# A change to a kernel

A Trainium2 kernel in raw Bass. Each change is traced through the code before it is run; then its result is given, and at the end why.

## The inputs

The reference program's inputs, by name, type and shape:

~~~text
x: float32 [16, 256, 256]
ctx_1024: float32 [16, 77, 256]
mask_Bx1xSxS2_bf1: bool [16, 1, 256, 77]
L0_attn_w_Q: float32 [256, 256]
L0_attn_w_K: float32 [256, 256]
L0_attn_w_V: float32 [256, 256]
L0_xattn_Wq: float32 [256, 256]
L0_xattn_bq: float32 [256]
L0_xattn_Wk: float32 [256, 256]
L0_xattn_bk: float32 [256]
L0_xattn_Wv: float32 [256, 256]
L0_xattn_bv: float32 [256]
L0_xattn_Wo: float32 [256, 256]
L0_xattn_bo: float32 [256]
L0_ffn_router_DE: float32 [256, 8]
L0_ffn_w1_eDF: float32 [8, 256, 704]
L0_ffn_w3_eDF: float32 [8, 256, 704]
L0_ffn_w2_eFD: float32 [8, 704, 256]
L0_ffn_ws1_DF: float32 [256, 704]
L0_ffn_ws3_DF: float32 [256, 704]
L0_ffn_ws2_FD: float32 [704, 256]
~~~

## The kernel

This version passes the check below. Parts that the changes do not touch are left out, as marked.

~~~python
import numpy as np
import concourse.bass as bass
from concourse import mybir
from contextlib import ExitStack
F32 = mybir.dt.float32
F16 = mybir.dt.float16
BF16 = mybir.dt.bfloat16
I32 = mybir.dt.int32
U32 = mybir.dt.uint32
U8 = mybir.dt.uint8
ALU = mybir.AluOpType
ACT = mybir.ActivationFunctionType
AX = mybir.AxisListType
NB, S, D = 16, 256, 256
SC = 77
SCP = 80
H, HD = 16, 16
P = 128
TT = S // P
KD = D // P
NE, F = 8, 704
FT = -(-F // P)
FR = F - (FT - 1) * P
NTOK = NB * S
EPS = 1e-5
SCALE = float(HD) ** -0.5
NEG = 1e9
HP = 2 * HD * 1
KM = 3 * HD
KX = KM + 1
W1 = KD * F
W2 = FT * D
EW = 2 * W1 + W2
NSLOT = (NTOK + NE * (P - 1)) // P
FH = F // 2
PAD_ROW = NTOK
def frow(ft):
    return P if ft < FT - 1 else FR
A, B, C, E, D_ = range(5)
LAST = NB + D_
def live(stage, i):
    return 0 <= i - stage < NB
class Batch:
    def __init__(self, stage, j, i):
        self.stage, self.j, self.i = stage, j, i
        self.c = i - stage
        self.par, self.b = self.c % 2, 2 * j + self.c
    def n(self, per, more):
        return self.j * (2 * per) + (per * self.c + more)
    def half(self, per, more):
        return self.j * per + (per * (self.c // 2) + more)
def before_iteration(per, j, i):
    if isinstance(j, int):
        return sum(n * min(max(i - stage, 0), NB) for stage, n in per.items())
    return j * (2 * sum(per.values())) + sum(n * (i - stage) for stage, n in per.items())
class Uses:
    def __init__(self, order, but=()):
        self.order = [u for u in order if u[1] not in but]
        self.per = {s: sum(u[0] == s for u in self.order) for s, _ in self.order}
    def before(self, batch, name):
        at = self.order.index((batch.stage, name))
        here = sum(not isinstance(batch.j, int) or live(s, batch.i) for s, _ in self.order[:at])
        return before_iteration(self.per, batch.j, batch.i) + here
    def after(self, batch, name):
        return self.before(batch, name) + 1
RING = 4
SLOTS_AHEAD = RING + 2
class Slot:
    def __init__(self, j, c):
        self.j, self.c, self.ring = j, c, c % RING
        self.s = j * RING + c
    def of(self, more):
        return Slot(self.j, self.c + more)
    def reads(self, more=0):
        return self.j * 16 + 16 * (self.c // RING + more)
    @property
    def exists(self):
        return not isinstance(self.s, int) or 0 <= self.s < NSLOT
def over_slots(eng, step):
    rounds = (NSLOT - 1 - SLOTS_AHEAD) // RING
    for s in range(SLOTS_AHEAD):
        step(Slot(0, s))
    with eng.Fori(0, rounds) as j:
        for c in range(RING):
            step(Slot(j, c + SLOTS_AHEAD))
    for s in range(SLOTS_AHEAD + rounds * RING, NSLOT + 1):
        step(Slot(0, s))
def at_least(eng, sem, value):
    if isinstance(value, int) and value <= 0:
        return
    eng.wait_ge(sem, value)
def decoder_layer(nc, x, ctx, mask, wq, wk, wv, xq, xbq, xk, xbk, xv, xbv, xo, xbo,
                  router, w1, w3, w2, s1, s3, s2, out):
    es = ExitStack()
    with es:
        def sem(name):
            return es.enter_context(nc.semaphore(name))
        TOTAL = 52800
        ALL = es.enter_context(nc.sbuf_tensor("ALL", [P, TOTAL], F32))
        BANKS = es.enter_context(nc.psum_tensor("BANKS", [P, 8, 512], F32))
        top = {"at": 0}
        def part(shape, dt=F32):
            per = int(np.prod(shape[1:]))
            size = {F32: 4, I32: 4, U32: 4, F16: 2, BF16: 2, U8: 1}[dt]
            words = -(-per * size // 32) * 8
            v = ALL[0:shape[0], top["at"]:top["at"] + words]
            top["at"] += words
            assert top["at"] <= TOTAL, top["at"]
            if dt != F32:
                v = v.bitcast(dt)
            v = v[:, 0:per]
            if len(shape) == 2:
                return v
            names = "abcd"[:len(shape) - 1]
            return v.rearrange(f"p ({' '.join(names)}) -> p {' '.join(names)}",
                               **{n: s for n, s in zip(names, shape[1:])})
        ident = part([P, P])
        identb = part([P, P], BF16)
        below = part([P, P], BF16)
        onesb = part([P, P], BF16)
        base = part([P, NE])
        e4096 = part([P, NE])
        erow = part([P, NE])
        slot_e = part([1, 64], I32)
        slot_i = part([1, 64], I32)
        consts_end = top["at"]
        experts = ALL[:, consts_end:consts_end + NE * EW]
        EARLY = 2
        top["at"] = consts_end + NE * EW
        G = part([P, RING, 2 * D])
        gT = part([P, 2, KD, P])
        th2 = part([P, F])
        u2 = part([P, F])
        mid2 = part([P, F])
        midT = part([P, FT, P])
        y2 = part([P, RING, D])
        idt = part([P, RING], I32)
        top["at"] = consts_end + EARLY * EW
        Wq, Wk, Wv = (part([P, KD, D]) for _ in range(3))
        Xq, Xk, Xv, Xo = (part([P, KD, D]) for _ in range(4))
        Wr = part([P, KD, NE])
# ... lines 142 to 147 left out
        R = part([P, 2, TT, 2 * D])
# ... lines 149 to 182 left out
        pr, prm, posf = part([P, TT, NE]), part([P, TT, NE]), part([P, TT])
        posi, toki = part([P, 2, TT], I32), part([P, 2, TT], I32)
        tokf = part([P, TT])
        one_tok, one_tok2 = part([P, 1]), part([P, 1])
        thd, ud = part([P, 2, S]), part([P, 2, S])
        mid = part([P, FT, S])
        fill = part([P, NTOK * (NE + 1) // P], I32)
        zrow = part([P, 2 * D // P])
        cnt, cnti, tiles = part([1, NE]), part([1, NE], I32), part([1, NE])
        cum = part([1, NE])
        srow, acc, accb = part([1, 64]), part([1, 2, 64]), part([1, 2, 64])
        qk_d = nc.dram_tensor("qk_parts", [4, D, S], F16, kind="Internal").ap()
        q2_d = nc.dram_tensor("q2_parts", [2, D, S], F16, kind="Internal").ap()
        k2_d = nc.dram_tensor("k2_parts", [2, D, SCP], F16, kind="Internal").ap()
        rows_d = nc.dram_tensor("token_rows", [NTOK + 1, 2 * D], F32, kind="Internal").ap()
        list_d = nc.dram_tensor("token_list", [NTOK * (NE + 1), 1], I32, kind="Internal").ap()
        loaded = sem("weights_loaded")
        loaded2 = sem("bias_loaded")
        early = sem("early_experts_loaded")
        late = sem("late_experts_loaded")
        consts = sem("constants_made")
        chain_c = sem("constants_chain")
        dram_init = sem("dram_initialised")
        x_in = [sem(f"x_loaded{i}") for i in range(2)]
        ln_v = [sem(f"ln{i}_variance") for i in range(3)]
        ln_r = [sem(f"ln{i}_rstd") for i in range(3)]
        ln_e = [sem(f"ln{i}_pool") for i in range(3)]
        ln_x = [sem(f"ln{i}_normed") for i in range(3)]
        a_full, a_free, a_hi = sem("a_bank_full"), sem("a_bank_free"), sem("a_high_parts")
        m_full, m_free, m_hi = sem("m_bank_full"), sem("m_bank_free"), sem("m_high_parts")
        a_wr, a_rd = sem("a_parts_written"), sem("a_stacks_built")
        k_wr, k_rd, k_hi = sem("k2_parts_written"), sem("k2_stack_built"), sem("k2_high_parts")
        c_in = [sem(f"context_loaded{i}") for i in range(2)]
        c_wr, c_rd = sem("c_parts_written"), sem("c_stacks_built")
        sm_full = [sem(f"max_bank{i}_full") for i in range(2)]
# ... lines 218 to 225 left out
        pos_ready = sem("positions_ready")
        listed = [sem(f"tokens_listed{i}") for i in range(2)]
        ff_full = [sem(f"ff_bank{i}_full") for i in range(2)]
        ff_free = [sem(f"ff_bank{i}_free") for i in range(2)]
        ff_tanh = sem("ff_tanh")
        rows_out = [sem(f"rows_written{i}") for i in range(2)]
        dve = sem("vector_chain")
        table = sem("slot_table_ready")
        id_in = [sem(f"slot_ids_loaded{i}") for i in range(RING)]
        g_in = [sem(f"slot_rows_gathered{i}") for i in range(RING)]
        y_out = [sem(f"slot_rows_scattered{i}") for i in range(RING)]
        gt_full, gt_free = sem("slot_xT_full"), sem("slot_xT_free")
        h1_full, h3_full = sem("slot_h1_full"), sem("slot_h3_full")
# ... lines 239 to 242 left out
        M_ORDER = [(B, "maxT"), (C, "maxT"), (B, "O0"), (B, "O1"), (B, "T0"), (B, "T1"), (B, "xT"), (B, "q")]
        A_ORDER = [(E, "out"), (E, "xT"), (E, "route"), (E, "rank"),
                   (A, "xT"), (A, "q"), (A, "k"), (A, "v"), (B, "ctxT"), (B, "k2"), (B, "v2"),
                   (C, "P0"), (C, "P1"), (B, "mean"), (C, "T0"), (C, "T1"), (C, "attnT")]
        M_FREE, M_FULL = Uses(M_ORDER), Uses(M_ORDER, ("O0", "O1"))
        A_FREE, A_FULL = Uses(A_ORDER), Uses(A_ORDER, ("P0", "P1"))
        X = Uses([(B, n) for n in range(8)] + [(C, n) for n in range(4)])
        bankA, bankM = BANKS[:, 5, :], BANKS[:, 4, :]
        CONSTS = 1
        A_WR, A_RD, K_WR, K_RD, C_WR, C_RD = (16 * n for n in (4, 12, 2, 6, 2, 6))
        def plain_wait(eng, sem_, value):
            if isinstance(value, int):
                at_least(eng, sem_, value)
                return
            with eng.register() as r:
                eng.reg_mov(r, value)
                eng.wait_ge(consts, CONSTS)
                eng.wait_ge(sem_, r)
        def split(ap, n):
            return ap.rearrange("p (n s) -> p n s", n=n)
        class Chain:
            def __init__(self, eng, start):
                self.eng, self.start, self.k = eng, start, 0
            def __call__(self, ins, before_plain=False):
                self.k += 1
                ins.then_inc(dve, 1)
                if before_plain:
                    plain_wait(self.eng, dve, self.start + self.k)
                else:
                    self.eng.wait_ge(dve, self.start + self.k)
        LINKS = {A: 2, B: 9, C: 6, E: 15, D_: 7}
        def over_iterations(eng, body):
            for i in range(6):
                body(0, i)
            with eng.Fori(3, NB // 2) as j:
                for i in range(2):
                    body(j, i)
            for i in range(NB, LAST):
                body(0, i)
        class Iteration:
            def __init__(self, j, i):
                self.j, self.i = j, i
            def __call__(self, stage, step, *args):
                if not isinstance(self.j, int) or live(stage, self.i):
                    step(Batch(stage, self.j, self.i), *args)
        def load_expert(eng, e, sem_):
            o = e * EW
            eng.dma_start(experts[:, o:o + W1].rearrange("p (k n) -> p k n", k=KD),
                          w1[e].rearrange("(k p) n -> p k n", p=P)).then_inc(sem_, 16)
            eng.dma_start(experts[:, o + W1:o + 2 * W1].rearrange("p (k n) -> p k n", k=KD),
                          w3[e].rearrange("(k p) n -> p k n", p=P)).then_inc(sem_, 16)
            eng.dma_start(experts[:, o + 2 * W1:o + 2 * W1 + (FT - 1) * D].rearrange("p (k n) -> p k n", n=D),
                          w2[e, 0:(FT - 1) * P, :].rearrange("(k p) n -> p k n", p=P)).then_inc(sem_, 16)
            eng.dma_start(experts[0:FR, o + 2 * W1 + (FT - 1) * D:o + EW],
                          w2[e, (FT - 1) * P:F, :]).then_inc(sem_, 16)
        @block.sync
        def _(sp):
# ... lines 300 to 304 left out
            def load(q):
                plain_wait(sp, x1_done, q.n(1, -1))
                sp.dma_start(xa[:, q.par], x[q.b].rearrange("(t p) d -> p t d", p=P)).then_inc(x_in[q.par], 16)
            def load_ctx(q):
                plain_wait(sp, mask_done, q.n(1, -1))
                sp.dma_start(cx[:, q.par], ctx[q.b]).then_inc(c_in[q.par], 16)
                sp.dma_start(mk[:, q.par], mask[q.b, 0].rearrange("(t p) c -> p t c", p=P)).then_inc(c_in[q.par], 16)
            def put_parts(dram, n, part_, sem_, width=S):
                sp.dma_start(dram[n].rearrange("(g p) t -> p g t", p=P)[:, :, 0:width],
                             part_[:, :, 0:width]).then_inc(sem_, 16)
# ... lines 315 to 320 left out
            def stack_a(q):
                plain_wait(sp, a_rd, q.n(A_RD, 0))
                plain_wait(sp, a_free, A_FREE.after(q, "k"))
                for n, p_ in enumerate((qh, ql, kh, kl)):
                    put_parts(qk_d, n, p_, a_wr)
                plain_wait(sp, a_wr, q.n(A_WR, A_WR))
                stack(Q1[:, q.par], qk_d, (0, 1, 0), S, a_rd)
                stack(K1[:, q.par], qk_d, (2, 2, 3), S, a_rd)
            def stack_k2(q):
                plain_wait(sp, k_rd, q.n(K_RD, 0))
                plain_wait(sp, a_free, A_FREE.after(q, "k2"))
                for n, p_ in enumerate((k2h, k2l)):
                    put_parts(k2_d, n, p_, k_wr, SC)
                plain_wait(sp, k_wr, q.n(K_WR, K_WR))
                stack(K2[:, q.par], k2_d, (0, 0, 1), SC, k_rd)
            def stack_q2(q):
                plain_wait(sp, c_rd, q.n(C_RD, 0))
                plain_wait(sp, m_free, M_FREE.after(q, "q"))
                put_parts(q2_d, 0, q2h, c_wr)
                put_parts(q2_d, 1, q2l, c_wr)
                plain_wait(sp, c_wr, q.n(C_WR, C_WR))
                stack(Q2, q2_d, (0, 1, 0), S, c_rd)
            def max_row(q, dst, src, sem_):
                plain_wait(sp, m_free, M_FREE.after(q, "maxT"))
                for k in range(2):
                    sp.dma_start(dst[64 * k + KM:64 * k + KM + 1].rearrange("p g s -> p (g s)"),
                                 src[8 * k:8 * k + 8, :]).then_inc(sem_, 16)
            def row_self(q):
                max_row(q, Q1[:, q.par], neg1, mrow1)
            def row_cross(q):
                max_row(q, Q2, neg2, mrow2)
            def rows(q):
                plain_wait(sp, ff_free[0], q.n(4, 4))
                sp.dma_start(rows_d[0:NTOK].rearrange("(b t p) c -> b p t c", t=TT, p=P)[q.b],
                             R[:, q.par]).then_inc(rows_out[q.par], 16)
            def body(j, i, more=True):
                on = Iteration(j, i)
                on(B, row_self)
                on(C, row_cross)
                on(A, stack_a)
                on(B, stack_k2)
                on(D_, rows)
                on(B, stack_q2)
                if more:
                    load(Batch(A, j, i + 1))
                    load_ctx(Batch(A, j, i + 1))
            load(Batch(A, 0, 0))
            load_ctx(Batch(A, 0, 0))
            for i in range(6):
                body(0, i)
            with sp.Fori(3, NB // 2 - 1) as j:
                for i in range(2):
                    body(j, i)
            for i in range(NB - 2, LAST):
                body(0, i, i + 1 < NB)
            for eng_sem in rows_out:
                sp.wait_ge(eng_sem, 16 * NB // 2)
            sp.wait_ge(table, 1)
            for e in range(EARLY, NE):
                load_expert(sp, e, late)
            def load_ids(q):
                plain_wait(sp, y_out[q.ring], q.reads())
                at = slot_i[0:1, q.s:q.s + 1] if isinstance(q.s, int) else slot_i[0:1, bass.ds(q.s, 1)]
                r = sp.value_load(at, min_val=0, max_val=NTOK * (NE + 1) - P)
                sp.dma_start(idt[:, q.ring:q.ring + 1], list_d[bass.ds(r, P), :]).then_inc(id_in[q.ring], 16)
            over_slots(sp, lambda q: load_ids(q) if q.exists else None)
        @block.tensor
        def _(pe):
            mm = pe.matmul
            pe.wait_ge(loaded, 12 * 16)
            pe.wait_ge(consts, CONSTS)
            def transpose_tokens(src, bank, full):
                for k in range(KD):
                    for t in range(TT):
                        last = pe.transpose(bank[:, k * S + t * P:k * S + t * P + P],
                                            src[:, t, k * P:k * P + P], ident)
                last.then_inc(full, 1)
            def project_T(bank, W, xT, full, width=S, step=S):
                for g in range(KD):
                    for k in range(KD):
                        last = mm(bank[:, g * step:g * step + width], W[:, k, g * P:g * P + P],
                                  xT[:, k, 0:width], start=(k == 0), stop=(k == KD - 1))
                last.then_inc(full, 1)
# ... lines 404 to 409 left out
            def a_use(q, name):
                at_least(pe, a_free, A_FREE.before(q, name))
            def m_use(q, name):
                at_least(pe, m_free, M_FREE.before(q, name))
            def a_xT(q):
                pe.wait_ge(ln_x[0], q.n(1, 1))
                a_use(q, "xT")
                transpose_tokens(xn[0], bankA, a_full)
            def a_q(q):
                a_use(q, "q")
                project_T(bankA, Wq, xTa, a_full)
            def a_k(q):
                a_use(q, "k")
                project_T(bankA, Wk, xTa, a_full)
            def a_v(q):
                a_use(q, "v")
                project(bankA, Wv, xTa, a_full)
            def ctx_T(q):
                pe.wait_ge(c_in[q.par], q.half(32, 32))
                a_use(q, "ctxT")
                for k in range(KD):
# ... lines 431 to 433 left out
            def ctx_k(q):
                a_use(q, "k2")
                project_T(bankA, Xk, cT, a_full, SC, SCP)
            def ctx_v(q):
                a_use(q, "v2")
                for k in range(KD):
                    last = mm(bankA[0:SC, 0:D], cT[:, k, 0:SC], Xv[:, k, :], start=(k == 0), stop=(k == KD - 1))
                last.then_inc(a_full, 1)
            def ctx_mean(q):
                a_use(q, "mean")
                mm(split(bankA[:, 0:D], H), mean77, V2[:, q.par, :, 0:HD], start=True, stop=True).then_inc(a_full, 1)
# ... lines 445 to 482 left out
            def x1_T(q):
                pe.wait_ge(ln_x[1], q.n(1, 1))
                m_use(q, "xT")
                transpose_tokens(xn[1], bankM, m_full)
            def q_cross(q):
                m_use(q, "q")
                project_T(bankM, Xq, xTb, m_full)
            def cross_ready(q):
                pe.wait_ge(c_rd, q.n(C_RD, C_RD))
                pe.wait_ge(k_rd, q.n(K_RD, K_RD))
                pe.wait_ge(mask_done, q.n(1, 1))
# ... lines 494 to 527 left out
            def attn_T(q):
                pe.wait_ge(attn_ready, q.n(1, 1))
                a_use(q, "attnT")
                transpose_tokens(attn, bankA, a_full)
            def out_proj(q):
                a_use(q, "out")
                project(bankA, Xo, aT, a_full)
            def x3_T(q):
                pe.wait_ge(ln_x[2], q.n(1, 1))
                a_use(q, "xT")
                transpose_tokens(xn[2], bankA, a_full)
# ... lines 539 to 570 left out
            def stacks_ready(q):
                pe.wait_ge(a_rd, q.n(A_RD, A_RD))
            def row_ready(q, sem_):
                pe.wait_ge(sem_, q.n(32, 32))
            def body(j, i):
                on = Iteration(j, i)
                on(B, stacks_ready)
                for h in range(H):
                    on(B, max_head, h)
                    if h == 2:
                        on(E, out_proj)
                    if h % 3 == 2:
                        on(D_, ff_up, h // 3)
                    if h == 8:
                        on(E, x3_T)
                    if h == 11:
                        on(E, route)
                    if h == 14:
                        on(E, rank)
                on(B, max_T, m1, 7)
                on(D_, ff_up, 5)
                on(C, cross_ready)
                for v in range(8):
                    on(C, max_cross, v)
                    if v == 3:
                        on(A, a_xT)
                on(A, a_q)
                on(C, max_T, m2, 3)
                on(A, a_k)
                on(B, row_ready, mrow1)
                for w in range(5):
                    for h in range(4 * w, min(4 * w + 4, H)):
                        on(B, exp_head, h)
                    if w == 1:
                        on(A, a_v)
                    if w == 2:
                        on(B, ctx_T)
                    if w == 3:
                        on(B, ctx_k)
                    if w == 4:
                        on(B, ctx_v)
                    if w > 0:
                        on(B, pv_self, w - 1)
                on(C, row_ready, mrow2)
                for w in range(5):
                    if w < 4:
                        on(C, exp_cross, 2 * w)
                        on(C, exp_cross, 2 * w + 1)
                    if w > 0:
                        on(C, pv_cross, w - 1)
                    if w in (1, 2):
                        on(B, heads_T, w - 1)
                on(B, ctx_mean)
                on(B, x1_T)
                on(C, heads_T, 0)
                on(D_, ff_down, 0)
                on(C, heads_T, 1)
                on(B, q_cross)
                on(C, attn_T)
                on(D_, ff_down, 1)
            over_iterations(pe, body)
            pe.wait_ge(early, 64 * EARLY)
            pe.wait_ge(late, 64 * (NE - EARLY))
            pe.wait_ge(table, 1)
            pe.wait_ge(m_free, NB * len(M_ORDER))
            pe.wait_ge(a_free, NB * len(A_ORDER))
            pe.wait_ge(ff_free[0], NB * 4)
            def slot_xT(q):
                pe.wait_ge(g_in[q.ring], q.reads(1))
                at_least(pe, gt_free, q.s)
                for k in range(KD):
                    last = pe.transpose(BANKS[:, 6, k * P:k * P + P], G[:, q.ring, k * P:k * P + P], ident)
                last.then_inc(gt_full, 1)
            def slot_up(q, e, first, bank, full):
                for n in range(2):
                    for k in range(KD):
                        last = mm(BANKS[:, bank + n, 0:FH], gT[:, q.ring % 2, k, :],
                                  experts[:, bass.ds(e + (first + k * F + n * FH), FH)],
                                  start=(k == 0), stop=(k == KD - 1))
                last.then_inc(full, 1)
            def slot_midT(q):
                pe.wait_ge(mid_done, q.s + 1)
                at_least(pe, mt_free, q.s)
                for f in range(FT):
                    r = frow(f)
                    last = pe.transpose(BANKS[0:r, 4 + f // 3, (f % 3) * P:(f % 3) * P + P],
                                        mid2[:, f * P:f * P + r], ident)
                last.then_inc(mt_full, 1)
            def slot_down(q, e):
                pe.wait_ge(mt_free, q.s + 1)
                at_least(pe, y_ready, q.s)
                for f in range(FT):
                    r = frow(f)
                    last = mm(BANKS[:, 7, 0:D], midT[0:r, f, :],
                              experts[0:r, bass.ds(e + (2 * W1 + f * D), D)],
                              start=(f == 0), stop=(f == FT - 1))
                last.then_inc(y_full, 1)
            def entry(q):
                at = slot_e[0:1, q.s:q.s + 1] if isinstance(q.s, int) else slot_e[0:1, bass.ds(q.s, 1)]
                return pe.value_load(at, min_val=0, max_val=(NE - 1) * EW)
            def step(q):
                after, before = q.of(1), q.of(-1)
                if after.exists:
                    slot_xT(after)
                if q.exists:
                    e = entry(q)
                    pe.wait_ge(gt_free, q.s + 1)
                    at_least(pe, u_done, q.s)
                    slot_up(q, e, 0, 0, h1_full)
                if before.exists:
                    slot_midT(before)
                if q.exists:
                    slot_up(q, e, W1, 2, h3_full)
                if before.exists:
                    slot_down(before, entry(before))
            slot_xT(Slot(0, 0))
            over_slots(pe, step)
        @block.scalar
        def _(act):
            def copy(dst, src, sem_, scale=1.0):
                act.activation(dst, src, ACT.Copy, scale=scale).then_inc(sem_, 1)
            def parts_hi(dst, bank, bias, width, step, sem_):
                for g in range(KD):
                    act.activation(dst[:, g, 0:width], bank[:, g * step:g * step + width], ACT.Identity,
                                   bias=bias[:, g:g + 1]).then_inc(sem_, 1)
            act.wait_ge(loaded2, 64)
            act.wait_ge(consts, CONSTS)
            def flat(ap):
                return ap.rearrange("p k s -> p (k s)")
            def a_xT(q):
                act.wait_ge(a_full, A_FULL.after(q, "xT"))
                copy(flat(xTa), bankA, a_free)
            def a_hi_part(q, name, dst):
                act.wait_ge(a_full, A_FULL.after(q, name))
                at_least(act, a_wr, q.n(A_WR, 0))
                copy(flat(dst), bankA, a_hi)
            def a_v(q):
                act.wait_ge(a_full, A_FULL.after(q, "v"))
                for t in range(TT):
                    ins = act.activation(V1[:, q.par, t, :, 0:HD], split(bankA[:, t * D:t * D + D], H), ACT.Copy)
                ins.then_inc(a_free, 1)
            def ctx_T(q):
                act.wait_ge(a_full, A_FULL.after(q, "ctxT"))
                copy(cT[:, :, 0:SC], split(bankA[:, 0:KD * SCP], KD)[:, :, 0:SC], a_free)
            def ctx_k(q):
                act.wait_ge(a_full, A_FULL.after(q, "k2"))
                at_least(act, k_wr, q.n(K_WR, 0))
                parts_hi(k2h, bankA, bk, SC, SCP, k_hi)
            def ctx_mean(q):
                act.wait_ge(a_full, A_FULL.after(q, "mean"))
                copy(vmean[:, q.par], bankA[:, 0:D], a_free)
            def neg(q, dst, row_sem):
                act.wait_ge(m_full, M_FULL.after(q, "maxT"))
                at_least(act, row_sem, q.n(32, 0))
                copy(dst, bankM[0:H, 0:S], m_free, scale=-1.0)
# ... lines 726 to 737 left out
            def heads(q, u):
                if q.stage == B:
                    act.wait_ge(pv1, q.n(4, 2 * u + 2))
                    copy(flat(OT[:, 2 * u:2 * u + 2, :]), bankM, m_free)
                else:
                    act.wait_ge(pv2, q.n(4, 2 * u + 2))
                    copy(flat(OT2[:, 2 * u:2 * u + 2, :]), bankA, a_free)
            def x1_T(q):
                act.wait_ge(m_full, M_FULL.after(q, "xT"))
                copy(flat(xTb), bankM, m_free)
            def attn_T(q):
                act.wait_ge(a_full, A_FULL.after(q, "attnT"))
                copy(flat(aT), bankA, a_free)
            def q_cross(q):
                act.wait_ge(m_full, M_FULL.after(q, "q"))
                at_least(act, c_wr, q.n(C_WR, 0))
                parts_hi(q2h, bankM, bq, S, S, m_hi)
            def x3_T(q):
                act.wait_ge(a_full, A_FULL.after(q, "xT"))
                copy(flat(xTc[:, q.par]), bankA, a_free)
            def gate_tanh(q):
                act.wait_ge(top_found, q.n(1, 1))
                act.activation(tg, top8[:, :, 0], ACT.Tanh, scale=0.5).then_inc(gated, 1)
# ... lines 761 to 765 left out
            def body(j, i):
                on = Iteration(j, i)
                on(D_, ff, 0)
                on(D_, ff, 1)
                on(E, x3_T)
                on(D_, ff, 2)
                on(E, gate_tanh)
                on(D_, ff, 3)
                on(D_, ff, 4)
                on(B, neg, neg1, mrow1)
                on(D_, ff, 5)
                on(A, a_xT)
                on(A, a_hi_part, "q", qh)
                on(C, neg, neg2, mrow2)
                on(A, a_hi_part, "k", kh)
                for w in range(5):
                    for h in range(4 * w, min(4 * w + 4, H)):
                        on(B, exp_head, h)
                    if w == 1:
                        on(A, a_v)
                    if w == 2:
                        on(B, ctx_T)
                    if w == 3:
                        on(B, ctx_k)
                    if w in (2, 4):
                        on(B, heads, w // 2 - 1)
                for w in range(5):
                    if w < 4:
                        on(C, exp_cross, 2 * w)
                        on(C, exp_cross, 2 * w + 1)
                    if w in (2, 4):
                        on(C, heads, w // 2 - 1)
                on(B, ctx_mean)
                on(B, x1_T)
                on(B, q_cross)
                on(C, attn_T)
            over_iterations(act, body)
            act.wait_ge(dve, NB * sum(LINKS.values()))
            act.wait_ge(ff_free[0], NB * 4)
            act.wait_ge(m_free, NB * len(M_ORDER))
            act.wait_ge(a_free, NB * len(A_ORDER))
            act.wait_ge(table, 1)
            def slot_xT(q):
                act.wait_ge(gt_full, q.s + 1)
                copy(gT[:, q.ring % 2].rearrange("p k s -> p (k s)"), BANKS[:, 6, 0:KD * P], gt_free)
            def slot_tanh(q):
                act.wait_ge(h1_full, q.s + 1)
                at_least(act, u_done, q.s)
                act.activation(split(th2, 2), BANKS[:, 0:2, 0:FH], ACT.Tanh, scale=0.5).then_inc(t_done, 1)
            def slot_midT(q):
                act.wait_ge(mt_full, q.s + 1)
                act.activation(midT[:, 0:3, :].rearrange("p f s -> p (f s)"), BANKS[:, 4, 0:3 * P], ACT.Copy)
                act.activation(midT[:, 3:FT - 1, :].rearrange("p f s -> p (f s)"), BANKS[:, 5, 0:2 * P], ACT.Copy)
                act.activation(midT[0:FR, FT - 1, :], BANKS[0:FR, 5, 2 * P:3 * P], ACT.Copy).then_inc(mt_free, 1)
            def step(q):
                if q.of(1).exists:
                    slot_xT(q.of(1))
                if q.exists:
                    slot_tanh(q)
                if q.of(-1).exists:
                    slot_midT(q.of(-1))
            slot_xT(Slot(0, 0))
            over_slots(act, step)
        @block.vector
        def _(v):
            v.wait_ge(consts, CONSTS)
            v.wait_ge(loaded2, 64)
            def stats(q, n, src, link):
                for t in range(TT):
                    ins = v.bn_stats(st[:, n, t, :], src[:, t, :])
                link(ins, True)
                for t in range(TT):
                    ins = v.bn_aggr(mv[:, n, t, :], st[:, n, t, :])
                link(ins)
                v.tensor_scalar(ve[:, n, :], mv[:, n, :, 1], EPS, None, ALU.add).then_inc(ln_v[n], 1)
            def norm(q, n, src):
                v.wait_ge(ln_r[n], q.n(1, 1))
                for t in range(TT):
                    ins = v.tensor_scalar(xn[n][:, t, :], src[:, t, :], mv[:, n, t, 0:1], rstd[:, n, t:t + 1],
                                          ALU.subtract, ALU.mult)
                ins.then_inc(ln_x[n], 1)
            def a_stats(q, link):
                v.wait_ge(x_in[q.par], q.half(16, 16))
                stats(q, 0, xa[:, q.par], link)
            def a_norm(q):
                norm(q, 0, xa[:, q.par])
            def a_lo_part(q, n, dst, hi):
                v.wait_ge(a_hi, q.n(2, n + 1))
                at_least(v, a_wr, q.n(A_WR, 0))
                v.tensor_tensor(dst.rearrange("p k s -> p (k s)"), bankA, hi.rearrange("p k s -> p (k s)"),
                                ALU.subtract).then_inc(a_free, 1)
            def parts_lo_bias(dst, bank, bias, hi, width, step, free):
                for g in range(KD):
                    ins = v.scalar_tensor_tensor(dst[:, g, 0:width], bank[:, g * step:g * step + width],
                                                 bias[:, g:g + 1], hi[:, g, 0:width], ALU.add, ALU.subtract)
                ins.then_inc(free, 1)
            def ctx_mask(q, link):
                v.wait_ge(c_in[q.par], q.half(32, 32))
                link(v.tensor_reduce(anyk[:, q.par, :], mk[:, q.par], AX.X, ALU.max))
                v.tensor_scalar(nany[:, q.par, :], anyk[:, q.par, :], -1.0, 1.0, ALU.mult, ALU.add)
                link(v.tensor_scalar(any9, anyk[:, q.par, :], NEG, None, ALU.mult))
                for t in range(TT):
                    ins = v.tensor_scalar(madd[:, q.par, t, 0:SC], mk[:, q.par, t, :], 1.0, any9[:, t:t + 1],
                                          ALU.subtract, ALU.mult)
                link(ins)
                v.wait_ge(a_full, A_FULL.after(q, "ctxT"))
                v.tensor_copy(one_tok, tokf[:, 0:1]).then_inc(mask_done, 1)
            def ctx_k(q):
                v.wait_ge(k_hi, q.n(2, 2))
                at_least(v, k_wr, q.n(K_WR, 0))
                parts_lo_bias(k2l, bankA, bk, k2h, SC, SCP, a_free)
            def ctx_v(q):
                v.wait_ge(a_full, A_FULL.after(q, "v2"))
                v.tensor_tensor(V2[:, q.par, :, 0:HD], split(bankA[0:SC, 0:D], H), split(bv[0:SC], H), ALU.add)\
                    .then_inc(a_free, 1)
            def max_head(q, h):
                k, g = h % 2, h // 2
                v.wait_ge(sm_full[k], X.after(q, g))
                v.tensor_reduce(m1[:, :, 8 * k + g], split(BANKS[:, k, :], TT), AX.X, ALU.max).then_inc(sm_free[k], 1)
            def normalise(q, t, link, scale=None):
                bank, full, free, nfull, nfree = ((bankM, m_full, m_free, M_FULL, M_FREE) if q.stage == B
                                                  else (bankA, a_full, a_free, A_FULL, A_FREE))
                v.wait_ge(full, nfull.after(q, f"T{t}"))
                heads = split(bank, H)
                link(v.reciprocal(rden, heads[:, :, HD]))
                if scale is not None:
                    link(v.tensor_scalar(rden, rden, scale, None, ALU.mult))
                v.tensor_tensor(split(tmp, H), heads[:, :, 0:HD], rden.unsqueeze(2).broadcast_to([P, H, HD]),
                                ALU.mult).then_inc(free, 1)
                v.wait_ge(free, nfree.after(q, f"T{t}"))
            def x1_tile(q, t, link):
                normalise(q, t, link)
                link(v.tensor_tensor(x1[:, q.par, t, :], xa[:, q.par, t, :], tmp, ALU.add))
            def x1_stats(q, link):
                v.tensor_copy(one_tok, tokf[:, 0:1]).then_inc(x1_done, 1)
                stats(q, 1, x1[:, q.par], link)
            def x1_norm(q):
                norm(q, 1, x1[:, q.par])
            def q_cross(q):
                v.wait_ge(m_hi, q.n(2, 2))
                at_least(v, c_wr, q.n(C_WR, 0))
                parts_lo_bias(q2l, bankM, bq, q2h, S, S, m_free)
            def max_cross(q, n):
                k, quad, t = n % 2, (n // 2) % 2, n // 4
                v.wait_ge(sm_full[k], X.after(q, n // 2))
                v.tensor_reduce(m2[:, t, 8 * k + 4 * quad:8 * k + 4 * quad + 4], split(BANKS[:, k, 0:4 * SC], 4),
                                AX.X, ALU.max).then_inc(sm_free[k], 1)
            def attn_tile(q, t, link):
                normalise(q, t, link, anyk[:, q.par, t:t + 1])
# ... lines 915 to 925 left out
            def x2_norm(q):
                norm(q, 2, x2[:, q.par])
            def route(q, link):
                v.wait_ge(a_full, A_FULL.after(q, "route"))
                v.tensor_copy(lg.rearrange("p t e -> p (t e)"), bankA[:, 0:TT * NE]).then_inc(a_free, 1)
                plain_wait(v, a_free, A_FREE.after(q, "route"))
                for t in range(TT):
                    link(v.max(top8[:, t, :], lg[:, t, :]), True)
# ... lines 934 to 947 left out
            def rank(q, link):
# ... lines 949 to 957 left out
                v.tensor_copy(one_tok, tokf[:, 0:1]).then_inc(pos_ready, 1)
                v.tensor_tensor(base, base, bankA[:, 2 * NE:3 * NE], ALU.add).then_inc(a_free, 1)
            def ff(q, f, link):
                k, r = f % 2, frow(f)
                v.wait_ge(ff_tanh, q.n(FT, f + 1))
                link(v.scalar_tensor_tensor(ud[0:r, k, :], thd[0:r, k, :], 1.0, BANKS[0:r, 6 + k, 0:S],
                                            ALU.add, ALU.mult))
                if f == 0:
                    at_least(v, ff_full[0], q.n(4, 0))
                v.scalar_tensor_tensor(mid[0:r, f, :], ud[0:r, k, :], 0.5, BANKS[0:r, 6 + k, S:2 * S],
                                       ALU.mult, ALU.mult).then_inc(ff_free[k], 1)
            def ff_out(q, link):
                v.wait_ge(ff_full[0], q.n(4, 4))
                v.tensor_tensor(R[:, q.par, :, D:2 * D], split(BANKS[:, 6, :], TT), x2[:, q.par], ALU.add)\
                    .then_inc(ff_free[0], 1)
                link(v.tensor_copy(one_tok, tokf[:, 0:1]))
            def body(j, i):
                on = Iteration(j, i)
                link = Chain(v, before_iteration(LINKS, j, i))
                for h in range(3):
                    on(B, max_head, h)
                on(E, x2_tile, link)
                for h in range(3, 6):
                    on(B, max_head, h)
                on(E, x2_norm)
                on(D_, ff, 0, link)
                for h in range(6, 9):
                    on(B, max_head, h)
                on(D_, ff, 1, link)
                for h in range(9, 12):
                    on(B, max_head, h)
                on(D_, ff, 2, link)
                on(E, route, link)
                for h in range(12, 15):
                    on(B, max_head, h)
                on(D_, ff, 3, link)
                on(E, gated_rows, link)
                on(A, a_stats, link)
                on(B, max_head, 15)
                on(D_, ff, 4, link)
                on(E, rank, link)
                on(A, a_norm)
                on(D_, ff, 5, link)
                for n in range(8):
                    on(C, max_cross, n)
                on(A, a_lo_part, 0, ql, qh)
                on(A, a_lo_part, 1, kl, kh)
                on(B, ctx_mask, link)
                on(B, ctx_k)
                on(B, ctx_v)
                on(B, x1_tile, 0, link)
                on(B, x1_tile, 1, link)
                on(B, x1_stats, link)
                on(B, x1_norm)
                on(C, attn_tile, 0, link)
                on(C, attn_tile, 1, link)
                on(B, q_cross)
                on(D_, ff_out, link)
                want = sum(n for stage, n in LINKS.items() if not isinstance(j, int) or live(stage, i))
                assert link.k == want, (link.k, want, i)
            over_iterations(v, body)
            t0 = [NB * sum(LINKS.values())]
            def link(ins):
                t0[0] += 1
                ins.then_inc(dve, 1)
                v.wait_ge(dve, t0[0])
            v.wait_ge(a_free, NB * len(A_ORDER))
            link(v.tensor_tensor(cnt, base[0:1], e4096[0:1], ALU.subtract))
            link(v.tensor_scalar(cnt, cnt, float(P - 1), None, ALU.add))
            link(v.tensor_copy(cnti, cnt))
            link(v.tensor_scalar(cnti, cnti, 7, None, ALU.logical_shift_right))
            link(v.tensor_copy(tiles, cnti))
            link(v.tensor_copy(cum, tiles))
            for e in range(1, NE):
                link(v.tensor_tensor(cum[:, e:e + 1], cum[:, e:e + 1], cum[:, e - 1:e], ALU.add))
            link(v.memset(acc.rearrange("p a s -> p (a s)"), 0.0))
            for e in range(NE):
                link(v.tensor_scalar(accb[:, 0, :], srow, cum[:, e:e + 1], None, ALU.is_ge))
                link(v.tensor_tensor(acc[:, 0, :], acc[:, 0, :], accb[:, 0, :], ALU.add))
                link(v.scalar_tensor_tensor(acc[:, 1, :], accb[:, 0, :], tiles[:, e:e + 1], acc[:, 1, :],
                                            ALU.mult, ALU.add))
            link(v.tensor_tensor(accb[:, 1, :], srow, acc[:, 1, :], ALU.subtract))
            link(v.tensor_scalar(accb[:, 1, :], accb[:, 1, :], float(P), None, ALU.mult))
            link(v.scalar_tensor_tensor(accb[:, 0, :], acc[:, 0, :], float(NTOK), accb[:, 1, :], ALU.mult, ALU.add))
            link(v.tensor_copy(slot_i, accb[:, 0, :]))
            link(v.tensor_scalar(acc[:, 0, :], acc[:, 0, :], float(NE - 1), float(EW), ALU.min, ALU.mult))
            link(v.tensor_copy(slot_e, acc[:, 0, :]))
            for half in listed:
                v.wait_ge(half, 32 * NB // 2)
            v.memset(one_tok2, 0.0).then_inc(table, 1)
            def slot_u(q):
                v.wait_ge(t_done, q.s + 1)
                at_least(v, mid_done, q.s)
                v.scalar_tensor_tensor(split(u2, 2), split(th2, 2), 1.0, BANKS[:, 0:2, 0:FH], ALU.add, ALU.mult)\
                    .then_inc(u_done, 1)
                v.wait_ge(u_done, q.s + 1)
                v.wait_ge(h3_full, q.s + 1)
                at_least(v, mt_full, q.s)
                v.scalar_tensor_tensor(split(mid2, 2), split(u2, 2), 0.5, BANKS[:, 2:4, 0:FH], ALU.mult, ALU.mult)\
                    .then_inc(mid_done, 1)
            def slot_y(q):
                v.wait_ge(y_full, q.s + 1)
                at_least(v, y_out[q.ring], q.reads())
                v.tensor_tensor(y2[:, q.ring, :], BANKS[:, 7, 0:D], G[:, q.ring, D:2 * D], ALU.add).then_inc(y_ready, 1)
            def step(q):
                if q.exists:
                    slot_u(q)
                if q.of(-1).exists:
                    slot_y(q.of(-1))
            over_slots(v, step)
        @block.gpsimd
        def _(g):
            k = [0]
            def made(ins):
                k[0] += 1
                ins.then_inc(chain_c, 1)
                g.wait_ge(chain_c, k[0])
# ... lines 1075 to 1105 left out
            g.dma_start(rows_d[NTOK].rearrange("(p n) -> p n", p=P), zrow).then_inc(dram_init, 16)
            for e in range(EARLY):
                load_expert(g, e, early)
            g.wait_ge(dram_init, 32)
            def rstd_of(q, n):
                plain_wait(g, ln_v[n], q.n(1, 1))
                g.tensor_tensor(rstd[:, n, :], ve[:, n, :], mhalf, ALU.pow).then_inc(ln_r[n], 1)
            def list_tokens(q):
                plain_wait(g, pos_ready, q.n(1, 1))
                for t in range(TT):
                    g.indirect_dma_start(out=list_d, out_offset=bass.IndirectOffsetOnAxis(ap=posi[:, q.par, t:t + 1], axis=0),
                                         in_=toki[:, q.par, t:t + 1], in_offset=None).then_inc(listed[q.par], 16)
            def body(j, i):
                on = Iteration(j, i)
                on(E, rstd_of, 2)
                on(A, rstd_of, 0)
                on(E, list_tokens)
                on(B, rstd_of, 1)
            over_iterations(g, body)
            for half in listed:
                g.wait_ge(half, 32 * NB // 2)
            g.wait_ge(table, 1)
            def gather(q):
                plain_wait(g, id_in[q.ring], q.reads(1))
                plain_wait(g, y_ready, q.s - RING + 1)
                g.indirect_dma_start(out=G[:, q.ring, :], out_offset=None, in_=rows_d,
                                     in_offset=bass.IndirectOffsetOnAxis(ap=idt[:, q.ring:q.ring + 1], axis=0))\
                    .then_inc(g_in[q.ring], 16)
            def scatter(q):
                plain_wait(g, y_ready, q.s + 1)
                g.indirect_dma_start(out=out, out_offset=bass.IndirectOffsetOnAxis(ap=idt[:, q.ring:q.ring + 1], axis=0),
                                     in_=y2[:, q.ring, :], in_offset=None, bounds_check=NTOK - 1, oob_is_err=False)\
                    .then_inc(y_out[q.ring], 16)
            def step(q):
                if q.of(1).exists:
                    gather(q.of(1))
                if q.of(-1).exists:
                    scatter(q.of(-1))
            gather(Slot(0, 0))
            over_slots(g, step)
            for r in range(RING):
                g.wait_ge(y_out[r], 16 * ((NSLOT - r + RING - 1) // RING))
def kernel(x, ctx_1024, mask_Bx1xSxS2_bf1, L0_attn_w_Q, L0_attn_w_K, L0_attn_w_V,
           L0_xattn_Wq, L0_xattn_bq, L0_xattn_Wk, L0_xattn_bk, L0_xattn_Wv, L0_xattn_bv,
           L0_xattn_Wo, L0_xattn_bo, L0_ffn_router_DE, L0_ffn_w1_eDF, L0_ffn_w3_eDF, L0_ffn_w2_eFD,
           L0_ffn_ws1_DF, L0_ffn_ws3_DF, L0_ffn_ws2_FD):
    import concourse.bacc as bacc
    from concourse.bass_utils import run_bass_kernel_spmd
    def T(w):
        return np.ascontiguousarray(np.asarray(w).T)
    given = {
        "x": x, "ctx": ctx_1024, "mask": np.asarray(mask_Bx1xSxS2_bf1).view(np.uint8),
        "wq": L0_attn_w_Q, "wk": L0_attn_w_K, "wv": L0_attn_w_V,
        "xq": T(L0_xattn_Wq), "xbq": L0_xattn_bq, "xk": T(L0_xattn_Wk), "xbk": L0_xattn_bk,
# ... lines 1160 to 1165 left out
    for name, a in given.items():
        a = np.ascontiguousarray(np.asarray(a))
        arrays["in_" + name] = a
        aps[name] = nc.dram_tensor("in_" + name, a.shape, mybir.dt.from_np(a.dtype), kind="ExternalInput").ap()
    out = nc.dram_tensor("out", (NTOK, D), F32, kind="ExternalOutput").ap()
    decoder_layer(nc, out=out, **aps)
    r = run_bass_kernel_spmd(nc, [arrays], core_ids=[0])
    return r.results[0]["out"].reshape(NB, S, D)
~~~

## The check

Each version is built for the chip and then run in the instruction-level simulator with its race detector on. The run must end, and the outputs must be finite and agree with the reference within bounds. A version can fail by a data race, a semaphore race, a deadlock, NaN or inf, wrong values, a read of memory that it has not written, or a refusal by the build. The simulator fills memory that was never written with NaN and refuses most reads of bytes that still belong to an earlier tile.

## Change 1, to the kernel above

~~~diff
--- before.py
+++ after.py
@@ -63,7 +63,8 @@
         return before_iteration(self.per, batch.j, batch.i) + here
     def after(self, batch, name):
         return self.before(batch, name) + 1
-RING = 4
+RING = 6
+GATHER = 3
 SLOTS_AHEAD = RING + 2
 class Slot:
     def __init__(self, j, c):
@@ -123,6 +124,7 @@
         erow = part([P, NE])
         slot_e = part([1, 64], I32)
         slot_i = part([1, 64], I32)
+        slot_n = part([1, 64], I32)
         consts_end = top["at"]
         experts = ALL[:, consts_end:consts_end + NE * EW]
         EARLY = 2
@@ -199,7 +201,8 @@
         loaded = sem("weights_loaded")
         loaded2 = sem("bias_loaded")
         early = sem("early_experts_loaded")
-        late = sem("late_experts_loaded")
+        late = [sem(f"expert{e}_loaded") for e in range(NE)]
+        experts_ready = sem("experts_ready")
         consts = sem("constants_made")
         chain_c = sem("constants_chain")
         dram_init = sem("dram_initialised")
@@ -373,17 +376,38 @@
                     body(j, i)
             for i in range(NB - 2, LAST):
                 body(0, i, i + 1 < NB)
-            for eng_sem in rows_out:
-                sp.wait_ge(eng_sem, 16 * NB // 2)
+            for half in rows_out:
+                sp.wait_ge(half, 16 * NB // 2)
+            for half in listed:
+                sp.wait_ge(half, 32 * NB // 2)
             sp.wait_ge(table, 1)
-            for e in range(EARLY, NE):
-                load_expert(sp, e, late)
             def load_ids(q):
                 plain_wait(sp, y_out[q.ring], q.reads())
                 at = slot_i[0:1, q.s:q.s + 1] if isinstance(q.s, int) else slot_i[0:1, bass.ds(q.s, 1)]
                 r = sp.value_load(at, min_val=0, max_val=NTOK * (NE + 1) - P)
                 sp.dma_start(idt[:, q.ring:q.ring + 1], list_d[bass.ds(r, P), :]).then_inc(id_in[q.ring], 16)
-            over_slots(sp, lambda q: load_ids(q) if q.exists else None)
+            def expert_ready(e):
+                sp.wait_ge(late[e], 64)
+                sp.sem_inc(experts_ready, 1)
+            def step(q):
+                if q.exists:
+                    load_ids(q)
+                if isinstance(q.s, int):
+                    if q.s == 1:
+                        for e in range(EARLY, NE):
+                            load_expert(sp, e, late[e])
+                    if q.s == 2:
+                        sp.wait_ge(early, 64 * EARLY)
+                        sp.sem_inc(experts_ready, 1)
+                    if q.s == RING - 1:
+                        expert_ready(EARLY)
+                        expert_ready(EARLY + 1)
+                    if RING <= q.s < SLOTS_AHEAD:
+                        expert_ready(EARLY + 2 + q.s - RING)
+                    if q.s == SLOTS_AHEAD - 1:
+                        for e in range(EARLY + 2 + SLOTS_AHEAD - RING, NE):
+                            expert_ready(e)
+            over_slots(sp, step)
         @block.tensor
         def _(pe):
             mm = pe.matmul
@@ -629,8 +653,6 @@
                 on(C, attn_T)
                 on(D_, ff_down, 1)
             over_iterations(pe, body)
-            pe.wait_ge(early, 64 * EARLY)
-            pe.wait_ge(late, 64 * (NE - EARLY))
             pe.wait_ge(table, 1)
             pe.wait_ge(m_free, NB * len(M_ORDER))
             pe.wait_ge(a_free, NB * len(A_ORDER))
@@ -665,15 +687,14 @@
                               experts[0:r, bass.ds(e + (2 * W1 + f * D), D)],
                               start=(f == 0), stop=(f == FT - 1))
                 last.then_inc(y_full, 1)
-            def entry(q):
-                at = slot_e[0:1, q.s:q.s + 1] if isinstance(q.s, int) else slot_e[0:1, bass.ds(q.s, 1)]
-                return pe.value_load(at, min_val=0, max_val=(NE - 1) * EW)
+            def entry(q, of=slot_e, low=0, high=(NE - 1) * EW):
+                at = of[0:1, q.s:q.s + 1] if isinstance(q.s, int) else of[0:1, bass.ds(q.s, 1)]
+                return pe.value_load(at, min_val=low, max_val=high)
             def step(q):
                 after, before = q.of(1), q.of(-1)
-                if after.exists:
-                    slot_xT(after)
                 if q.exists:
                     e = entry(q)
+                    plain_wait(pe, experts_ready, entry(q, slot_n, 1, NE))
                     pe.wait_ge(gt_free, q.s + 1)
                     at_least(pe, u_done, q.s)
                     slot_up(q, e, 0, 0, h1_full)
@@ -681,6 +702,8 @@
                     slot_midT(before)
                 if q.exists:
                     slot_up(q, e, W1, 2, h3_full)
+                if after.exists:
+                    slot_xT(after)
                 if before.exists:
                     slot_down(before, entry(before))
             slot_xT(Slot(0, 0))
@@ -818,12 +841,12 @@
                 act.activation(midT[:, 3:FT - 1, :].rearrange("p f s -> p (f s)"), BANKS[:, 5, 0:2 * P], ACT.Copy)
                 act.activation(midT[0:FR, FT - 1, :], BANKS[0:FR, 5, 2 * P:3 * P], ACT.Copy).then_inc(mt_free, 1)
             def step(q):
-                if q.of(1).exists:
-                    slot_xT(q.of(1))
                 if q.exists:
                     slot_tanh(q)
                 if q.of(-1).exists:
                     slot_midT(q.of(-1))
+                if q.of(1).exists:
+                    slot_xT(q.of(1))
             slot_xT(Slot(0, 0))
             over_slots(act, step)
         @block.vector
@@ -1040,10 +1063,11 @@
             link(v.tensor_scalar(accb[:, 1, :], accb[:, 1, :], float(P), None, ALU.mult))
             link(v.scalar_tensor_tensor(accb[:, 0, :], acc[:, 0, :], float(NTOK), accb[:, 1, :], ALU.mult, ALU.add))
             link(v.tensor_copy(slot_i, accb[:, 0, :]))
-            link(v.tensor_scalar(acc[:, 0, :], acc[:, 0, :], float(NE - 1), float(EW), ALU.min, ALU.mult))
+            link(v.tensor_scalar(acc[:, 0, :], acc[:, 0, :], float(NE - 1), None, ALU.min))
+            link(v.tensor_scalar(accb[:, 0, :], acc[:, 0, :], float(2 - EARLY), 1.0, ALU.add, ALU.max))
+            link(v.tensor_copy(slot_n, accb[:, 0, :]))
+            link(v.tensor_scalar(acc[:, 0, :], acc[:, 0, :], float(EW), None, ALU.mult))
             link(v.tensor_copy(slot_e, acc[:, 0, :]))
-            for half in listed:
-                v.wait_ge(half, 32 * NB // 2)
             v.memset(one_tok2, 0.0).then_inc(table, 1)
             def slot_u(q):
                 v.wait_ge(t_done, q.s + 1)
@@ -1122,8 +1146,6 @@
                 on(E, list_tokens)
                 on(B, rstd_of, 1)
             over_iterations(g, body)
-            for half in listed:
-                g.wait_ge(half, 32 * NB // 2)
             g.wait_ge(table, 1)
             def gather(q):
                 plain_wait(g, id_in[q.ring], q.reads(1))
@@ -1137,11 +1159,12 @@
                                      in_=y2[:, q.ring, :], in_offset=None, bounds_check=NTOK - 1, oob_is_err=False)\
                     .then_inc(y_out[q.ring], 16)
             def step(q):
-                if q.of(1).exists:
-                    gather(q.of(1))
+                if q.of(GATHER).exists:
+                    gather(q.of(GATHER))
                 if q.of(-1).exists:
                     scatter(q.of(-1))
-            gather(Slot(0, 0))
+            for s in range(GATHER):
+                gather(Slot(0, s))
             over_slots(g, step)
             for r in range(RING):
                 g.wait_ge(y_out[r], 16 * ((NSLOT - r + RING - 1) // RING))
~~~

### Trace

1. The hunks in order.
 - `RING = 6`, `GATHER = 3`: ring buffers `G`, `y2`, `idt`, the semaphores `id_in`, `g_in`, `y_out`, and the loop bounds of `over_slots`.
 - `slot_n`: a new [1, 64] I32 row ahead of `consts_end`.
 - `late` becomes eight semaphores; `experts_ready` is new.
 - Sync: waits on `listed`, expert loads move behind slot 1's ids, and `expert_ready` counts are added.
 - Tensor: the waits on `early` and `late` go, a per-slot wait on `experts_ready` comes, and `slot_xT(after)` moves later.
 - Scalar: `slot_xT` moves to the end of the step.
 - Vector: `slot_n` is computed and the `listed` wait is dropped.
 - Gpsimd: the `listed` wait is dropped; gathers run three slots ahead instead of one.

2. Loop numbers. `NSLOT = (NTOK + NE * (P - 1)) // P` = (4096 + 1016) // 128 = 39, so slots are 0 to 38. `SLOTS_AHEAD` = 8 and `rounds = (NSLOT - 1 - SLOTS_AHEAD) // RING` = 30 // 6 = 5. The prologue covers s = 0..7, the register loop s = 8..37, the tail s = 38, 39. In the loop `Slot(j, c + 8)` has s = 6j + c + 8. At j = 0, c = 0: ring 2, `reads()` = 16, matching the one earlier use of ring 2 (slot 2). At j = 4, c = 5: Slot(4, 13), s = 37. The numbering holds.

3. Space. Late layout in words: constants 128 + 3·64 + 3·8 + 3·64 = 536; experts 8·4352 = 34816; `G` 3072; `gT` 512; `th2`, `u2`, `mid2` 2112; `midT` 768; `y2` 1536; `idt` 8. The total is 43360 of 52800. The early layout grows by 64 words and has parts left out, so its sum cannot be formed.

4. `slot_n` bytes. `link(v.tensor_copy(slot_n, accb[:, 0, :]))` writes it after `accb` is refilled; the previous reader of `accb`, the copy to `slot_i`, is itself linked. The value is max(min(e, 7) + 0, 1), so 1 for experts 0 to 2 clipped at 1 and up to 7 for expert 7. Correction: expert 2 gives 2; only experts 0 and 1 give 1. The tensor engine reads it after `pe.wait_ge(table, 1)`, and the increment of `table` follows the last link.

5. Does `experts_ready` reach the number that belongs to each expert? Sync raises it to 1 at s = 2 after `early`; at s = 5 experts 2 and 3 make it 3; s = 6 adds expert 4 (4); s = 7 adds expert 5 (5), then `range(6, 8)` adds 6 and 7 (7). Expert e ≥ 2 is present once the count is e, which is what `slot_n` holds. Each `late[e]` collects four DMAs of 16 and is waited for at 64, the full sum, as the Trainium skill's DMA page requires for landed data.

6. Can sync starve itself? `load_ids` at s = 6 waits `y_out[0]` ≥ 16, which needs slot 0 finished. By then the count is 3, so slot 0 must hold expert 3 or lower. Similarly s = 7 needs slot 1 with expert 4 or lower. That depends on routing, and only a very lopsided router would break it, so this is a possible data dependence rather than a finding.

7. Removed `listed` waits. Sync now has `sp.wait_ge(half, 32 * NB // 2)` before `table` and before any `load_ids`, so `list_d` is complete when read. Gathers wait `id_in`, whose DMA sync issued after `rows_out` and `listed`; row data and index buffers are therefore ordered too.

8. Moved `slot_xT`. Tensor order in a step: first half of up, midT of the previous slot, second half, xT of the next, down of the previous. Scalar order: tanh, midT, xT. Down of q−1 waits `mt_free` ≥ q, incremented by scalar's midT, which precedes its xT wait; tensor's xT waits `gt_free` ≥ q + 1, already required by `pe.wait_ge(gt_free, q.s + 1)` earlier in the step. No circular wait. `gT[:, q.ring % 2]`: with ring 6, ring 5 to ring 0 goes from parity 1 to 0, so alternation survives. Scalar overwrites the half used by q−1 only after `gt_full` ≥ q + 2, issued behind slot q−1's up matmuls, and the tensor skill states that MATMULs complete in program order.

9. Ring reuse by early gathers. At step s, gather(s + 3) waits `y_ready` ≥ s + 3 − 6 + 1 = s − 2, so slot s − 3 is summed and its `G` half is free. Since the ring is 6, s + 3 and s − 3 share a buffer. `idt` is rewritten only after `y_out[ring]`. These close.

10. Do the gathers stop at slot 38? The guard is `if q.of(GATHER).exists:` and the property reads `return not isinstance(self.s, int) or 0 <= self.s < NSLOT`. In the register loop `s` is not an int, so the guard is always true. The old version looked one slot ahead: its loop ran s = 6..37 (rounds = 32 // 4 = 8), so its furthest gather was 38, valid. Now the loop also ends at s = 37, but the look-ahead is 3.
 - First trip, s = 8: gather 11, valid.
 - Middle trip, j = 2, c = 0: s = 20, gather 23, ring 5, valid.
 - Last trip, j = 4: s = 32, 33, 34, 35 gather 35, 36, 37, 38, all valid. Then s = 36 gathers 39 and s = 37 gathers 40. Neither slot exists.

11. What happens at s = 36? `q.of(3)` is Slot(4, 15): s = 39, ring 3. `plain_wait(g, id_in[q.ring], q.reads(1))` demands 4·16 + 16·(15 // 6 + 1) = 64 + 48 = 112. Who increments `id_in[3]`? Only `load_ids`, for slots 3, 9, 15, 21, 27, 33: six DMAs, 96 in all. Sync's step uses `q` itself; its loop ends at 37, its tail does 38 (ring 2), and slot 39 is an int there, so `q.exists` is false. The semaphore stops at 96 and gpsimd waits for 112 with nothing left to add to it.

12. Can anything downstream relieve it? Gpsimd runs its own stream in order, so `scatter` of slot 35 and later is never issued, and the final waits on `y_out` are never reached. The `DMA` loads on sync need only scatters up to slot 32, issued at step 33, so they complete and do not add a seventh use of ring 3. Slots 39 and 40 thus cannot be read as a stray access either: the wait comes before the indirect DMA.

13. Weighing. The unmet wait at s = 36 is certain on every schedule and every routing, because it follows from the constants 39, 6 and 3 alone. The routing dependence of step 6 is only possible, and would also be a hang. No race or illegal operand showed in the printed lines. Forecast: gpsimd is expected to stop in the last trip of its slot loop, waiting on `id_in[3]` ≥ 112 with 96 as the most it can hold, so the run should end in a hang.

Verdict before the run: it deadlocks (chance of passing: 3 in 100).

### Result

The version deadlocked.

~~~text
DeadlockException: Deadlock detected!
simulate(): machine quiescent with 5 timeline(s) still parked — deadlock:
  The program has branches, so an instruction said to be still to come may never run.
  Core 0: PL is stuck at I-10874 (RegisterMove, just before kernel.py:1153): slot_ids_loaded3 (Sem177) is 96 and must be >= 112. Everything found on this core that adds to it has run; SP I-963 (DMACopy, kernel.py:388) is the last in program order.
  Core 0: SP is stuck at I-10937 (EventSemaphore, just after kernel.py:388): barrier_Pool_Activation_PE_DVE_SP_release (Sem97) is 0 and must be >= 1. PL I-10940 (EventSemaphore) would add 4, but comes 30 instructions after I-10874, where PL is stuck.
  Core 0: PE is stuck at I-10933 (EventSemaphore, just after kernel.py:686): barrier_Pool_Activation_PE_DVE_SP_release (Sem97) is 0 and must be >= 1. PL I-10940 (EventSemaphore) would add 4, but comes 30 instructions after I-10874, where PL is stuck.
  Core 0: DVE is stuck at I-10935 (EventSemaphore, just after kernel.py:1085): barrier_Pool_Activation_PE_DVE_SP_release (Sem97) is 0 and must be >= 1. PL I-10940 (EventSemaphore) would add 4, but comes 30 instructions after I-10874, where PL is stuck.
  Core 0: ACT is stuck at I-10931 (EventSemaphore, just after kernel.py:842): barrier_Pool_Activation_PE_DVE_SP_release (Sem97) is 0 and must be >= 1. PL I-10940 (EventSemaphore) would add 4, but comes 30 instructions after I-10874, where PL is stuck.
~~~

## Trying a fix

Step 11 of the trace found this fault: `slot_ids_loaded3` is `id_in[3]`, 96 from six loads against the 112 asked for slot 39. The repair can leave the last `GATHER` slots to the integer tail, where `exists` can refuse them; `over_slots` fixes that border for all engines.

~~~diff
--- before.py
+++ after.py
@@ -79,5 +79,5 @@
         return not isinstance(self.s, int) or 0 <= self.s < NSLOT
 def over_slots(eng, step):
-    rounds = (NSLOT - 1 - SLOTS_AHEAD) // RING
+    rounds = (NSLOT - GATHER - SLOTS_AHEAD) // RING
     for s in range(SLOTS_AHEAD):
         step(Slot(0, s))
~~~

`rounds` becomes 28 // 6 = 4, so the register loop covers slots 8 to 31 and gathers 34 at most. The tail covers 32 to 39 with integers, so gathers 39 and 40 are refused and all scatters are issued; the final counts of `y_out` are then met. More unrolled steps mean more register loads, and the last scatters and the output values have not been checked yet. Both risks look small. Chance of passing: 91 in 100.

The patched version passed the check.

The run confirms that the shorter register loop lets every engine reach its end, with the outputs within bounds. The patch cures the fault and adds no wait; all of the change stays, and 8 slot steps instead of 2 are unrolled in the tail. It does not show that the `expert_ready` counts hold for a lopsided routing, a place still to mend. The patched version was not run on a chip.

## Why change 1 failed

A wait ends only when its semaphore reaches the value asked for; that comes from the code and the message. Before the change, the 1 in `(NSLOT - 1 - SLOTS_AHEAD) // RING` matched a look-ahead of one slot, so the always-true guard in the register loop did no harm. A chip would hang too: the Trainium skill's hang guide lists unsatisfiable semaphore waits as a cause.

The trace in hindsight. The forecast was right, and steps 10 and 11 decided it. Step 12 is borne out as well, since the other four engines stand at the barrier that Pool has yet to release.

The `experts_ready` doubt of step 6 did not strike with this routing. The patched version leaves those lines alone, so it keeps the doubt for a lopsided routing, which was not run. Step 6 was also incomplete: `slot_down(before)` for slot 0 stands behind the `experts_ready` wait of slot 1, so slot 1 too must hold expert 3 or lower. By the same order slot 2 must hold expert 4 or lower before sync can pass s = 7. The early space sum, which step 3 left open because of left-out lines, did not stop the build.

To carry over. When a change lengthens a look-ahead inside a register loop whose existence guard tests only Python ints, check that the last trip plus the look-ahead stays within the last slot; if it does not, lower the trip count or keep the missing slots out of the look-ahead in another way. Then compare the last wait's value with the total that the producer ever adds.
